# Start-up of the encoder: first weight chunk loaded, split and multiplied in column pieces, with warm-up matmuls and a re-rotated ScalarE loop

A Trainium2 kernel in raw Bass, reviewed for correctness before it was run.

## The reference

~~~python
import numpy as np
import jax
import jax.numpy as jnp
def _softmax(x, axis=-1):
    return jax.nn.softmax(x, axis=axis)
def _gelu(x):
    return jax.nn.gelu(x, approximate=True)
def _silu(x):
    return jax.nn.silu(x)
def _sigmoid(x):
    return jax.nn.sigmoid(x)
def _layernorm(x, axis=-1, eps=1e-05):
    m = jnp.mean(x, axis=axis, keepdims=True)
    v = jnp.var(x, axis=axis, keepdims=True)
    return (x - m) / jnp.sqrt(v + eps)
def _scatter_add(tgt, idx, src, axis=0):
    return tgt.at[idx].add(src)
def _segment_sum(src, seg, n):
    return jax.ops.segment_sum(src, seg, n)
kernel_name = 'mk_rec_standalone_d1_rec_r8_7edb0b'
def setup_inputs(seed: int=0):
    np.random.seed(seed)
    _w = jnp.asarray
    def _rec_inputs():
        import jax
        import jax.numpy as jnp
        _rk = jax.random.key(seed)
        r_x = -0.000520686 + 1.00062 * jax.random.normal(jax.random.fold_in(_rk, 1), (512, 2, 1024), jnp.float32)
        return r_x
    r_x = _rec_inputs()
    def _L0_rec_setup():
        import jax, jax.numpy as jnp
        import numpy as np
        B, L, D, F = (1024, 2, 1024, 4096)
        key = jax.random.key(seed)
        k1, k2, k3 = jax.random.split(key, 3)
        scale = 1.0 / np.sqrt(D)
        x = jax.random.normal(k1, (B, L, D), dtype=jnp.float32)
        W_enc = jax.random.normal(k2, (L, D, F), dtype=jnp.float32) * scale
        b_enc = jnp.zeros((F,), dtype=jnp.float32)
        W_dec = jax.random.normal(k3, (L, F, D), dtype=jnp.float32) * scale
        b_dec = jnp.zeros((L, D), dtype=jnp.float32)
        return {'x': x, 'W_enc': W_enc, 'b_enc': b_enc, 'W_dec': W_dec, 'b_dec': b_dec}
    _L0_rec_all = _L0_rec_setup()
    _L0_rec_in = {k: v for k, v in _L0_rec_all.items() if k in ('W_enc', 'b_enc', 'W_dec', 'b_dec')}
    del _L0_rec_all
    return {'r_x': r_x, 'L0_rec_W_enc': _L0_rec_in['W_enc'], 'L0_rec_b_enc': _L0_rec_in['b_enc'], 'L0_rec_W_dec': _L0_rec_in['W_dec'], 'L0_rec_b_dec': _L0_rec_in['b_dec']}
def reference(r_x, L0_rec_W_enc, L0_rec_b_enc, L0_rec_W_dec, L0_rec_b_dec):
    import jax
    import jax.numpy as jnp
    def _L0_rec_ref(x, W_enc, b_enc, W_dec, b_dec):
        import jax, jax.numpy as jnp
        import numpy as np
        B, L, D, F = (1024, 2, 1024, 4096)
        f = jax.nn.relu(jnp.einsum('bld,ldf->bf', x, W_enc) + b_enc)
        x_hat = jnp.einsum('bf,lfd->bld', f, W_dec) + b_dec
        return x_hat
    y = _L0_rec_ref(r_x, L0_rec_W_enc, L0_rec_b_enc, L0_rec_W_dec, L0_rec_b_dec)
    return y
_drawn_inputs = setup_inputs
def setup_inputs(seed=0):
    import zlib
    import numpy as np
    out = dict(_drawn_inputs(seed))
    spreads = {'L0_rec_b_enc': (0.0, 0.1), 'L0_rec_b_dec': (0.0, 0.1)}
    factors = {}
    for name, (base, spread) in spreads.items():
        noise = np.random.default_rng([zlib.crc32(name.encode()), seed]).standard_normal(out[name].shape)
        drawn = base * np.exp(spread * noise) if base else spread * noise
        out[name] = jnp.asarray(drawn.astype(out[name].dtype))
    for name, factor in factors.items():
        out[name] = (out[name] * factor).astype(out[name].dtype)
    return out
~~~

## The kernel before

This version passed the check below.

~~~python
from contextlib import ExitStack
import concourse.bass as bass
from concourse import mybir
def autoencoder_kernel(nc, xT, w_enc, b_enc, w_dec, b_dec, outT):
    F32 = mybir.dt.float32
    F32R = mybir.dt.float32r
    ACT = mybir.ActivationFunctionType
    ALU = mybir.AluOpType
    P = 128
    K, B = xT.shape
    LAYERS, F, D = w_dec.shape
    BANKS = 8
    W = BANKS * P
    ENC_K, DEC_K = K // P, F // P
    ENC_PASSES, DEC_PASSES = F // W, LAYERS * D // W
    assert D == W and B == 512
    ENC_CHUNKS = ENC_PASSES * ENC_K
    SPLIT = 4
    RAW = 8
    AHEAD = SPLIT - 1
    assert ENC_K % RAW == 0 and DEC_K % RAW == 0 and RAW % SPLIT == 0
    ENC_ROUNDS, DEC_ROUNDS = ENC_K // RAW, DEC_K // RAW
    DEC_FIRST = ENC_PASSES * ENC_ROUNDS
    w_enc = w_enc.rearrange("l d f -> (l d) f")
    with ExitStack() as ctx:
        def sbuf(name, shape, dt=F32):
            return ctx.enter_context(nc.sbuf_tensor(name, shape, dt))
        def sem(name):
            return ctx.enter_context(nc.semaphore(name))
        x_sb = sbuf("x_sb", [P, ENC_K, B])
        f_sb = sbuf("f_sb", [P, DEC_K, B])
        w_raw = sbuf("w_raw", [P, RAW, W])
        w_hi = sbuf("w_hi", [P, SPLIT, W], F32R)
        w_lo = sbuf("w_lo", [P, SPLIT, W], F32R)
        v_hi = sbuf("v_hi", [P, SPLIT, B], F32R)
        v_lo = sbuf("v_lo", [P, SPLIT, B], F32R)
        out_sb = sbuf("out_sb", [P, BANKS, B])
        b_enc_sb = sbuf("b_enc_sb", [P, DEC_K])
        b_dec_sb = sbuf("b_dec_sb", [P, DEC_PASSES * BANKS])
        sums = ctx.enter_context(nc.psum_tensor("sums", [P, BANKS, B], F32))
        w_loaded = [sem(f"w_loaded{s}") for s in range(RAW)]
        x_loaded = [sem(f"x_loaded{j}") for j in range(ENC_K)]
        bias_loaded = sem("bias_loaded")
        hi_done = sem("hi_done")
        lo_done = sem("lo_done")
        tile_multiplied = sem("tile_multiplied")
        bank_drained = sem("bank_drained")
        stored = [sem(f"stored{m}") for m in range(BANKS)]
        block = ctx.enter_context(nc.Block())
        @block.sync
        def _(sp):
            def load_w(src, rounds, j):
                if type(rounds) is not int or rounds * RAW + j >= RAW:
                    sp.wait_ge(lo_done, rounds * RAW + (j - RAW + 1))
                sp.dma_start(w_raw[:, j % RAW, :], src).then_inc(w_loaded[j % RAW], 16)
            def store(h):
                for m in range(BANKS):
                    sp.wait_ge(bank_drained, (ENC_PASSES + h) * BANKS + m + 1)
                    row = (h * BANKS + m) * P
                    sp.dma_start(outT[row:row + P, :], out_sb[:, m, :]).then_inc(stored[m], 16)
            for j in range(ENC_K):
                sp.dma_start(x_sb[:, j, :], xT[j * P:(j + 1) * P, :]).then_inc(x_loaded[j], 16)
                load_w(w_enc[j * P:(j + 1) * P, 0:W], 0, j)
            sp.dma_start(b_enc_sb[:], b_enc).then_inc(bias_loaded, 16)
            sp.dma_start(b_dec_sb[:], b_dec).then_inc(bias_loaded, 16)
            with sp.Fori(1, ENC_PASSES) as g:
                for j in range(ENC_K):
                    load_w(w_enc[j * P:(j + 1) * P, bass.ds(g * W, W)], g * ENC_ROUNDS, j)
            for h in range(DEC_PASSES):
                first = DEC_FIRST + h * DEC_ROUNDS
                for j in range(RAW):
                    load_w(w_dec[h, j * P:(j + 1) * P, :], first, j)
                if h > 0:
                    store(h - 1)
                with sp.Fori(1, DEC_ROUNDS) as r:
                    for j in range(RAW):
                        load_w(w_dec[h, bass.ds(r * (RAW * P) + j * P, P), :], r + first, j)
            store(DEC_PASSES - 1)
            for m in range(BANKS):
                sp.wait_ge(stored[m], DEC_PASSES * 16)
        @block.scalar
        def _(act):
            def hi(v, rounds, j):
                act.wait_ge(w_loaded[j % RAW], (rounds + (j // RAW + 1)) * 16)
                if type(rounds) is not int or rounds * RAW + j >= SPLIT:
                    act.wait_ge(tile_multiplied, rounds * (RAW * BANKS) + (j + 1 - SPLIT) * BANKS)
                nc.scalar.copy(v_hi[:, j % SPLIT, :], v)
                nc.scalar.copy(w_hi[:, j % SPLIT, :], w_raw[:, j % RAW, :]).then_inc(hi_done, 1)
            def hi_x(rounds, j):
                act.wait_ge(x_loaded[j], 16)
                hi(x_sb[:, j, :], rounds, j)
            def drain_encoder(g, rounds):
                act.wait_ge(bias_loaded, 32)
                for m in range(BANKS):
                    act.wait_ge(tile_multiplied, rounds * (RAW * BANKS) + (m + 1 - BANKS))
                    tile = g * BANKS + m
                    nc.scalar.activation(f_sb[:, bass.ds(tile, 1), :], sums[:, m:m + 1, :], ACT.Relu,
                                         bias=b_enc_sb[:, bass.ds(tile, 1)]).then_inc(bank_drained, 1)
            def drain_decoder(h):
                rounds = DEC_FIRST + (h + 1) * DEC_ROUNDS
                for m in range(BANKS):
                    act.wait_ge(tile_multiplied, rounds * (RAW * BANKS) + (m + 1 - BANKS))
                    if h > 0:
                        act.wait_ge(stored[m], h * 16)
                    tile = h * BANKS + m
                    nc.scalar.activation(out_sb[:, m, :], sums[:, m, :], ACT.Identity,
                                         bias=b_dec_sb[:, tile:tile + 1]).then_inc(bank_drained, 1)
            for j in range(AHEAD):
                hi_x(0, j)
            with act.Fori(0, ENC_PASSES - 1) as g:
                for j in range(AHEAD, ENC_K):
                    hi_x(g * ENC_ROUNDS, j)
                for j in range(AHEAD):
                    hi_x((g + 1) * ENC_ROUNDS, j)
                drain_encoder(g, (g + 1) * ENC_ROUNDS)
            for j in range(AHEAD, ENC_K):
                hi_x((ENC_PASSES - 1) * ENC_ROUNDS, j)
            act.wait_ge(bank_drained, (ENC_PASSES - 1) * BANKS)
            for j in range(AHEAD):
                hi(f_sb[:, j, :], DEC_FIRST, j)
            drain_encoder(ENC_PASSES - 1, DEC_FIRST)
            act.wait_ge(bank_drained, ENC_PASSES * BANKS)
            for h in range(DEC_PASSES):
                first = DEC_FIRST + h * DEC_ROUNDS
                for j in range(AHEAD, RAW):
                    hi(f_sb[:, j, :], first, j)
                with act.Fori(1, DEC_ROUNDS) as r:
                    for j in range(RAW):
                        hi(f_sb[:, bass.ds(r * RAW + j, 1), :], r + first, j)
                if h + 1 < DEC_PASSES:
                    for j in range(AHEAD):
                        hi(f_sb[:, j, :], first + DEC_ROUNDS, j)
                drain_decoder(h)
        @block.vector
        def _(dve):
            def lo(v, rounds, j):
                dve.wait_ge(hi_done, rounds * RAW + (j + 1))
                nc.vector.tensor_tensor(v_lo[:, j % SPLIT, :], v, v_hi[:, j % SPLIT, :].bitcast(F32),
                                        ALU.subtract)
                nc.vector.tensor_tensor(w_lo[:, j % SPLIT, :], w_raw[:, j % RAW, :],
                                        w_hi[:, j % SPLIT, :].bitcast(F32),
                                        ALU.subtract).then_inc(lo_done, 1)
            with dve.Fori(0, ENC_PASSES) as g:
                for j in range(ENC_K):
                    lo(x_sb[:, j, :], g * ENC_ROUNDS, j)
            for h in range(DEC_PASSES):
                first = DEC_FIRST + h * DEC_ROUNDS
                with dve.Fori(0, DEC_ROUNDS) as r:
                    for j in range(RAW):
                        lo(f_sb[:, bass.ds(r * RAW + j, 1), :], r + first, j)
        @block.tensor
        def _(pe):
            def multiply(rounds, j, start=False, stop=False, drained=None):
                pe.wait_ge(hi_done, rounds * RAW + (j + 1))
                pe.wait_ge(lo_done, rounds * RAW + (j + 1))
                s = j % SPLIT
                for m in range(BANKS):
                    if drained is not None:
                        pe.wait_ge(bank_drained, drained + (m + 1))
                    cols = slice(m * P, (m + 1) * P)
                    out = sums[:, m, :]
                    nc.tensor.matmul(out, w_hi[:, s, cols], v_hi[:, s, :], start=start, stop=False)
                    nc.tensor.matmul(out, w_hi[:, s, cols], v_lo[:, s, :], start=False, stop=False)
                    nc.tensor.matmul(out, w_lo[:, s, cols], v_hi[:, s, :], start=False,
                                     stop=stop).then_inc(tile_multiplied, 1)
            multiply(0, 0, start=True)
            with pe.Fori(0, ENC_PASSES) as g:
                for j in range(1, ENC_K):
                    multiply(g * ENC_ROUNDS, j, stop=j == ENC_K - 1)
                multiply((g + 1) * ENC_ROUNDS, 0, start=True, drained=g * BANKS)
            for h in range(DEC_PASSES):
                first = DEC_FIRST + h * DEC_ROUNDS
                if h > 0:
                    multiply(first, 0, start=True, drained=(ENC_PASSES + h - 1) * BANKS)
                for j in range(1, RAW):
                    multiply(first, j)
                with pe.Fori(1, DEC_ROUNDS - 1) as r:
                    for j in range(RAW):
                        multiply(r + first, j)
                for j in range(RAW):
                    multiply(first + DEC_ROUNDS - 1, j, stop=j == RAW - 1)
def kernel(r_x, L0_rec_W_enc, L0_rec_b_enc, L0_rec_W_dec, L0_rec_b_dec):
    import numpy as np
    import concourse.bacc as bacc
    from concourse.bass_utils import run_bass_kernel_spmd
    x, w_enc, b_enc, w_dec, b_dec = (np.asarray(a) for a in (
        r_x, L0_rec_W_enc, L0_rec_b_enc, L0_rec_W_dec, L0_rec_b_dec))
    batch, layers, width = x.shape
    arrays = {
        "xT": np.ascontiguousarray(x.reshape(batch, layers * width).T),
        "w_enc": np.ascontiguousarray(w_enc),
        "b_enc": np.ascontiguousarray(b_enc.reshape(-1, 128).T),
        "w_dec": np.ascontiguousarray(w_dec),
        "b_dec": np.ascontiguousarray(b_dec.reshape(-1, 128).T),
    }
    nc = bacc.Bacc("TRN2", target_bir_lowering=False, num_devices=1)
    args = [nc.dram_tensor(name, a.shape, mybir.dt.from_np(a.dtype), kind="ExternalInput").ap()
            for name, a in arrays.items()]
    out = nc.dram_tensor("outT", (layers * width, batch), mybir.dt.float32, kind="ExternalOutput").ap()
    autoencoder_kernel(nc, *args, out)
    result = run_bass_kernel_spmd(nc, [arrays], core_ids=[0])
    outT = result.results[0]["outT"]
    return np.ascontiguousarray(outT.T).reshape(batch, layers, width)
~~~

## The change

The change shortens the start of the kernel. The first weight chunk arrives in four DMAs of 256 columns, and ScalarE, VectorE and TensorE work on each piece as it lands instead of waiting for all 1024 columns. Until the first piece is ready, TensorE runs eight matmuls on a zeroed bf16 tile so that its clock is already released. Chunk 0 leaves the general helpers, so the loops of ScalarE and VectorE are re-cut around it; the steady state is meant to keep its order.

~~~diff
--- before.py
+++ after.py
@@ -18,8 +18,11 @@
     SPLIT = 4
     RAW = 8
     AHEAD = SPLIT - 1
     assert ENC_K % RAW == 0 and DEC_K % RAW == 0 and RAW % SPLIT == 0
+    PIECES = 4
+    PIECE = W // PIECES
+    WARM = 8
     ENC_ROUNDS, DEC_ROUNDS = ENC_K // RAW, DEC_K // RAW
     DEC_FIRST = ENC_PASSES * ENC_ROUNDS
     w_enc = w_enc.rearrange("l d f -> (l d) f")
     with ExitStack() as ctx:
@@ -34,14 +37,19 @@
         w_lo = sbuf("w_lo", [P, SPLIT, W], F32R)
         v_hi = sbuf("v_hi", [P, SPLIT, B], F32R)
         v_lo = sbuf("v_lo", [P, SPLIT, B], F32R)
         out_sb = sbuf("out_sb", [P, BANKS, B])
+        zeros = sbuf("zeros", [P, B], mybir.dt.bfloat16)
         b_enc_sb = sbuf("b_enc_sb", [P, DEC_K])
         b_dec_sb = sbuf("b_dec_sb", [P, DEC_PASSES * BANKS])
         sums = ctx.enter_context(nc.psum_tensor("sums", [P, BANKS, B], F32))
         w_loaded = [sem(f"w_loaded{s}") for s in range(RAW)]
         x_loaded = [sem(f"x_loaded{j}") for j in range(ENC_K)]
         bias_loaded = sem("bias_loaded")
+        piece_loaded = [sem(f"piece_loaded{q}") for q in range(PIECES - 1)]
+        hi_begun = sem("hi_begun")
+        lo_begun = sem("lo_begun")
+        zeros_set = sem("zeros_set")
         hi_done = sem("hi_done")
         lo_done = sem("lo_done")
         tile_multiplied = sem("tile_multiplied")
         bank_drained = sem("bank_drained")
@@ -59,9 +67,15 @@
                     row = (h * BANKS + m) * P
                     sp.dma_start(outT[row:row + P, :], out_sb[:, m, :]).then_inc(stored[m], 16)
             for j in range(ENC_K):
                 sp.dma_start(x_sb[:, j, :], xT[j * P:(j + 1) * P, :]).then_inc(x_loaded[j], 16)
-                load_w(w_enc[j * P:(j + 1) * P, 0:W], 0, j)
+                if j > 0:
+                    load_w(w_enc[j * P:(j + 1) * P, 0:W], 0, j)
+                else:
+                    for q in range(PIECES):
+                        cols = slice(q * PIECE, (q + 1) * PIECE)
+                        sp.dma_start(w_raw[:, 0, cols], w_enc[0:P, cols]).then_inc(
+                            piece_loaded[q] if q < PIECES - 1 else w_loaded[0], 16)
             sp.dma_start(b_enc_sb[:], b_enc).then_inc(bias_loaded, 16)
             sp.dma_start(b_dec_sb[:], b_dec).then_inc(bias_loaded, 16)
             with sp.Fori(1, ENC_PASSES) as g:
                 for j in range(ENC_K):
@@ -104,17 +118,25 @@
                         act.wait_ge(stored[m], h * 16)
                     tile = h * BANKS + m
                     nc.scalar.activation(out_sb[:, m, :], sums[:, m, :], ACT.Identity,
                                          bias=b_dec_sb[:, tile:tile + 1]).then_inc(bank_drained, 1)
-            for j in range(AHEAD):
+            act.wait_ge(x_loaded[0], 16)
+            nc.scalar.copy(v_hi[:, 0, :], x_sb[:, 0, :]).then_inc(hi_begun, 1)
+            for q in range(PIECES):
+                cols = slice(q * PIECE, (q + 1) * PIECE)
+                act.wait_ge(piece_loaded[q] if q < PIECES - 1 else w_loaded[0], 16)
+                nc.scalar.copy(w_hi[:, 0, cols], w_raw[:, 0, cols]).then_inc(
+                    hi_begun if q < PIECES - 1 else hi_done, 1)
+            for j in range(1, SPLIT):
                 hi_x(0, j)
             with act.Fori(0, ENC_PASSES - 1) as g:
-                for j in range(AHEAD, ENC_K):
+                for j in range(SPLIT, ENC_K):
                     hi_x(g * ENC_ROUNDS, j)
                 for j in range(AHEAD):
                     hi_x((g + 1) * ENC_ROUNDS, j)
                 drain_encoder(g, (g + 1) * ENC_ROUNDS)
-            for j in range(AHEAD, ENC_K):
+                hi_x((g + 1) * ENC_ROUNDS, AHEAD)
+            for j in range(SPLIT, ENC_K):
                 hi_x((ENC_PASSES - 1) * ENC_ROUNDS, j)
             act.wait_ge(bank_drained, (ENC_PASSES - 1) * BANKS)
             for j in range(AHEAD):
                 hi(f_sb[:, j, :], DEC_FIRST, j)
@@ -139,9 +161,23 @@
                                         ALU.subtract)
                 nc.vector.tensor_tensor(w_lo[:, j % SPLIT, :], w_raw[:, j % RAW, :],
                                         w_hi[:, j % SPLIT, :].bitcast(F32),
                                         ALU.subtract).then_inc(lo_done, 1)
-            with dve.Fori(0, ENC_PASSES) as g:
+            nc.vector.memset(zeros[:], 0.0).then_inc(zeros_set, 1)
+            dve.wait_ge(hi_begun, 1)
+            nc.vector.tensor_tensor(v_lo[:, 0, :], x_sb[:, 0, :], v_hi[:, 0, :].bitcast(F32),
+                                    ALU.subtract).then_inc(lo_begun, 1)
+            for q in range(PIECES):
+                cols = slice(q * PIECE, (q + 1) * PIECE)
+                if q < PIECES - 1:
+                    dve.wait_ge(hi_begun, q + 2)
+                else:
+                    dve.wait_ge(hi_done, 1)
+                nc.vector.tensor_tensor(w_lo[:, 0, cols], w_raw[:, 0, cols], w_hi[:, 0, cols].bitcast(F32),
+                                        ALU.subtract).then_inc(lo_begun if q < PIECES - 1 else lo_done, 1)
+            for j in range(1, ENC_K):
+                lo(x_sb[:, j, :], 0, j)
+            with dve.Fori(1, ENC_PASSES) as g:
                 for j in range(ENC_K):
                     lo(x_sb[:, j, :], g * ENC_ROUNDS, j)
             for h in range(DEC_PASSES):
                 first = DEC_FIRST + h * DEC_ROUNDS
@@ -162,9 +198,29 @@
                     nc.tensor.matmul(out, w_hi[:, s, cols], v_hi[:, s, :], start=start, stop=False)
                     nc.tensor.matmul(out, w_hi[:, s, cols], v_lo[:, s, :], start=False, stop=False)
                     nc.tensor.matmul(out, w_lo[:, s, cols], v_hi[:, s, :], start=False,
                                      stop=stop).then_inc(tile_multiplied, 1)
-            multiply(0, 0, start=True)
+            pe.wait_ge(zeros_set, 1)
+            for _ in range(WARM):
+                nc.tensor.matmul(sums[:, BANKS - 1, :], zeros[:, 0:P], zeros[:], start=True, stop=True)
+            for m in range(BANKS):
+                q = m * P // PIECE
+                if q < PIECES - 1:
+                    pe.wait_ge(hi_begun, q + 2)
+                else:
+                    pe.wait_ge(hi_done, 1)
+                cols = slice(m * P, (m + 1) * P)
+                out = sums[:, m, :]
+                nc.tensor.matmul(out, w_hi[:, 0, cols], v_hi[:, 0, :], start=True, stop=False)
+                if m == 0:
+                    pe.wait_ge(lo_begun, 1)
+                nc.tensor.matmul(out, w_hi[:, 0, cols], v_lo[:, 0, :], start=False, stop=False)
+                if q < PIECES - 1:
+                    pe.wait_ge(lo_begun, q + 2)
+                else:
+                    pe.wait_ge(lo_done, 1)
+                nc.tensor.matmul(out, w_lo[:, 0, cols], v_hi[:, 0, :], start=False,
+                                 stop=False).then_inc(tile_multiplied, 1)
             with pe.Fori(0, ENC_PASSES) as g:
                 for j in range(1, ENC_K):
                     multiply(g * ENC_ROUNDS, j, stop=j == ENC_K - 1)
                 multiply((g + 1) * ENC_ROUNDS, 0, start=True, drained=g * BANKS)
~~~

## The check

The check is the build for the chip, then a run in the instruction-level simulator with its race detector on. The run must end, and the outputs must be finite and agree with the reference within bounds. The ways it can end:

A. it passes
B. a data race: two accesses to the same memory (SBUF, PSUM or DRAM) that nothing orders, a PSUM bank conflict among them
C. a semaphore race: a wait that different increments can meet, or an increment or clear that is not ordered with a wait and can change what the wait sees
D. deadlock or hang: instructions wait on each other for ever, whether the build finds the cycle, the simulator stops, or the run times out
E. NaN or inf turns up in an output or on the way
F. wrong values: finite, but they differ from the reference by more than the check allows
G. a read of memory that was never written or still holds another tile's data, or an access out of bounds
H. the build refuses the kernel: no space, an operand or instruction that the hardware rules do not allow, or a check of the builder such as low-precision accumulation
I. the chip stops the program with an error

## The review, before the run

Constants: ENC_K=16, DEC_K=32, ENC_PASSES=4, DEC_PASSES=2, ENC_ROUNDS=2, DEC_ROUNDS=4, SPLIT=4, RAW=8, PIECE=256.

**Semaphore of the first weight slot.** Pieces 0 to 2 signal their own `piece_loaded[q]`, and piece 3 signals `w_loaded[0]`. That semaphore therefore still gains 16 for chunk 0. Chunk 8 then waits for `(0 + 2) * 16 = 32`, as before. No two DMAs in flight share one of these semaphores.

**Reuse of `w_raw` slot 0.** Chunk 8's load waits `lo_done >= 1`. VectorE raises that after its last piece, behind `dve.wait_ge(hi_done, 1)`. ScalarE raises `hi_done` only after waiting on all four loads. All DMA writes and all reads of the slot are thus ordered before the overwrite. Earlier compute instructions of an engine are covered by the increment on a later compute instruction; the old code already relied on this for `v_hi` and `v_lo`.

**`hi_begun`.** ScalarE increments it for `v_hi` (1) and pieces 0, 1, 2 (2, 3, 4); piece 3 makes `hi_done` 1. VectorE waits 1, then `q + 2` = 2, 3, 4, then `hi_done` 1. TensorE uses `q = m * P // PIECE`, giving 0,0,1,1,2,2,3,3, with the same thresholds. One engine does every increment, so each wait has one meaning.

**`lo_begun`.** `v_lo` gives 1 and pieces 0 to 2 give 2, 3, 4; piece 3 gives `lo_done` 1. TensorE waits 1 before its first use of `v_lo`, and `q + 2` or `lo_done` before each `w_lo` use. Concurrent pieces occupy disjoint columns.

**`tile_multiplied`.** The warm matmuls carry no increment. Chunk 0 gives exactly 8, so chunk 4's wait for `(4 + 1 - 4) * 8 = 8` still means chunk 0 is finished. That protects slot 0 of `w_hi`, `v_hi`, `w_lo` and `v_lo`; VectorE reaches the low parts through `hi_done >= 5`.

**ScalarE rotation, the place deserving least trust.** The old order per trip was chunks 3..15, next 0..2, drain. The new order is 0..3 before the loop, then per trip 4..15, next 0..2, drain, next 3. Unrolled, the sequence is identical. The last trip, g=2, splits chunk 3 of pass 3, and the tail runs 4..15. No chunk is lost or doubled. The moved call waits `tile_multiplied >= (g + 1) * 128`, the value that `drain_encoder` has just awaited for m=7, so that wait cannot block. Chunks 1..3 use an integer round and rightly skip the slot wait.

**VectorE trips.** Chunk 0 is in pieces, 1..15 are unrolled with thresholds 2..16, and `Fori(1, ENC_PASSES)` continues at 17. The encoder total remains 64.

**Deadlock.** SP issues loads 0 to 7 without waiting and first blocks at chunk 8 on `lo_done >= 1`. Chunk 0 needs only x and its four pieces. ScalarE's first wait on TensorE is at chunk 4. There is no cycle.

**PSUM.** Warm-up writes bank 7 with `start=True, stop=True`. The real m=7 group begins with `start=True`. Per the Trainium skill's "PSUM — Partial Sum Buffer", this clears the written bits over the bank and overwrites. Both writers are TensorE, in order, and ScalarE first reads bank 7 after `tile_multiplied` reaches 128. No engine collides there.

**Uninitialised reads.** `zeros` is fully set by VectorE and guarded by `zeros_set`. All 1024 columns of the first tiles are written before use.

**Space and operands.** The buffers total about 193 KiB per partition, below the roughly 208 KiB usable in the skill's "SBUF — State Buffer". Six semaphores bring the declared total to 43. The warm matmul takes bf16 [128,128] and [128,512] into one fp32 bank. The float32r operands are still produced by float32r writes, and all VectorE inputs start at partition 0.

**Numerics.** The same three products accumulate for every chunk; only the granularity of the first split changes.

A 91%, B 3%, C 2%, D 1%, E 0.5%, F 1%, G 0.5%, H 1%, I 0%.

Forecast: A.

## The result

The version passed the check.

## Which parts matter

Each of these was run through the same check:

- the change without its part at lines 108 to 111 (from `for j in range(AHEAD):`) of the kernel before: deadlocked ("DeadlockException: Deadlock detected! / simulate(): machine quiescent with 54 timeline(s) still parked — deadlock: /   core 0 I-1222: parked on SemWait { wait: SyncWait { sync_type: semaphore, id: 128, ant_name: Some("hi_begun"), wait_mode: sem_ge_imm, wait_value: Some(1), wait_reg: None }, receive_overhead_ns: 7 }")
- the change without its part at lines 143 to 166 (from `with dve.Fori(0, ENC_PASSES) as g:`) of the kernel before: passed the check

## Why

The version passed, so the account below explains why it holds. The two runs with a part left out test how the engines depend on each other.

**`hi_begun` links ScalarE's start to the other two engines.** In code order the holder comes first. ScalarE's new start raises the count with `nc.scalar.copy(v_hi[:, 0, :], x_sb[:, 0, :]).then_inc(hi_begun, 1)`, and its pieces 0 to 2 bring it to 4. Later in the code VectorE waits with `dve.wait_ge(hi_begun, 1)`, and TensorE waits for `q + 2`.

The run without lines 108 to 111 removes the only increments of `hi_begun` and keeps its waiters. It deadlocked on `hi_begun` with `wait_value: Some(1)`. Only VectorE's wait has that value, since TensorE's lowest is 2.

By the code, the others follow. TensorE stops at 2 after its warm-up, ScalarE stops at chunk 4 on `tile_multiplied >= 8`, and SP stops at the load of chunk 8 on `lo_done >= 1`. The message as shown names one of 54 parked timelines.

**The reverse dependence does not exist.** The run without lines 143 to 166 takes out VectorE's pieces, the memset, the warm-up and TensorE's pieces together, and it passed. ScalarE still copies in pieces there, and `hi_begun` rises to 4 with no waiter. `hi_done` becomes 1 only on the fourth piece, so the old whole-chunk waits still mean that all of chunk 0 is split. The VectorE and TensorE part is therefore not needed for a pass.

**Reads of each piece are ordered.** ScalarE waits for piece q's own semaphore before its copy. VectorE reads the same columns of `w_raw` and `w_hi` only after `hi_begun >= q + 2`, or `hi_done >= 1` for q=3. TensorE waits likewise, and uses `w_lo` only after `lo_begun >= q + 2` or `lo_done >= 1`. Waiting for `q + 1` instead would let an engine read columns one piece too early (not run).

**The old counts survive.** Piece 3 signals `w_loaded[0]`, so that semaphore gains 16 for chunk 0 and chunk 8 still waits for 32. ScalarE waits for each `piece_loaded[q]` as well. Chunk 0 raises `hi_done` and `lo_done` by 1 each and `tile_multiplied` by 8. The warm matmuls carry no increment. Had each raised `tile_multiplied`, chunk 4's wait for 8 could be met before chunk 0 was multiplied (not run).

**Bank 7 is shared by the warm-up and the real sum.** Both come from TensorE in program order. The real m=7 group opens with `start=True`, so it overwrites. ScalarE first reads the bank after `tile_multiplied >= 128`.

**ScalarE's rotation gives the old order.** Chunks 0 to 3 come first. Each trip then does 4 to 15, the next pass's 0 to 2, the drain, and `hi_x((g + 1) * ENC_ROUNDS, AHEAD)`. That call waits for `(g + 1) * 128`, which the drain has just reached. Without it, chunk 3 would be missing from passes 1 to 3 (not run).

**What the evidence does not settle.** No run isolates the rotation. The part at lines 108 to 111 also holds the change of the loop's start to `SPLIT`, while the moved call and the new tail lie after line 111. The mixture left would repeat chunk 3, but it stopped on `hi_begun` in chunk 0, before that could matter. No run removes the DMA pieces, the warm-up or the memset alone, and no timing is shown.

## On a chip

The simulator pass does not show that the warm-up saves time on a chip: the Trainium skill's page "TensorE: Matmul & The Clock Gate" gives a cold rate of about 427 ns for N=512, so eight matmuls span about 3.4 µs, roughly one activity window. That window runs freely, so the moment of release varies from run to run. Whether a matmul of zeros counts as activity like any other is not shown.

## The review in hindsight

The forecast was right. The deciding step was the count of `hi_begun`: 1 for `v_hi`, 2 to 4 for the pieces, then `hi_done`, matched against VectorE's and TensorE's thresholds, with the remark that one engine does every increment. The deadlock without ScalarE's start shows that those increments are needed: nothing else raises that count, and the first wait on it never ends.

The paragraph on `w_loaded[0]` and `hi_done` also holds. The run with old VectorE and TensorE code passed on ScalarE's piecewise start, which agrees with the last piece alone raising `hi_done`.

The place named as least trusted, ScalarE's rotation, was closed by unrolling the order and by the value `(g + 1) * 128`. That argument agrees with the code and with the pass, although no run tests the rotation alone. The totals of 43 semaphores and about 193 KiB per partition also agree with the declarations. No real flaw stands out.

## What to carry to other kernels

When a change adds a finer progress semaphore beside an old one, list its increments and its waits by engine. Here increments without waiters did no harm, while waiters without the increments deadlocked. Where one engine makes the pieces in order, the old semaphore can stay on the last piece, as `hi_done` does here. For pieces that come by DMA this need not hold, so check that a reader of the whole chunk also waits for their semaphores. When a run with a part left out stops early, do not take it as a test of code that comes after the stop.
